# A change to a kernel

A Trainium2 kernel in Tile for eight cores. Each change is traced through the code before it is run; then its result is given, and at the end why.

## The inputs

From the reference program:

~~~python
kernel_name = 'mk_adj_ffn_d1_adj_r2_e09bed'
~~~

The reference program's inputs, by name, type and shape, before any split over the cores:

~~~text
x: bfloat16 [128, 128, 256]
adj: bfloat16 [128, 128]
L0_gnn_Wq: bfloat16 [256, 256]
L0_gnn_bq: bfloat16 [256]
L0_gnn_Wk: bfloat16 [256, 256]
L0_gnn_bk: bfloat16 [256]
L0_gnn_Wv: bfloat16 [256, 256]
L0_gnn_bv: bfloat16 [256]
L0_gnn_Wo: bfloat16 [256, 256]
L0_gnn_bo: bfloat16 [256]
L0_ffn_Wg: bfloat16 [256, 8]
L0_ffn_bg: bfloat16 [8]
L0_ffn_W1: bfloat16 [8, 256, 384]
L0_ffn_b1: bfloat16 [8, 384]
L0_ffn_W2: bfloat16 [8, 384, 256]
L0_ffn_b2: bfloat16 [8, 256]
~~~

## The kernel

This version passes the check below. Parts that the changes do not touch are left out, as marked.

~~~python
import numpy as np
import concourse.bass as bass
from concourse import mybir
from concourse.replica_groups import get_cc_xor_peer_info
BF = mybir.dt.bfloat16
HF = mybir.dt.float16
F32 = mybir.dt.float32
I32 = mybir.dt.int32
U32 = mybir.dt.uint32
ALU = mybir.AluOpType
AF = mybir.ActivationFunctionType
AX = mybir.AxisListType
NB, D, NE, HID = 16, 256, 8, 384
SCALE = float(1.0 / np.sqrt(32.0))
DEN_SCALE = 2.0 ** -14
SEGS = [(0, 10), (10, 16)]
NSEG = len(SEGS)
CAPS = [(b - a) * 128 for a, b in SEGS]
BS = 128
W = D + 4
BIG = 1 << 20
NBLKS = [(2 * 128 * (b - a) - NE) // BS + NE for a, b in SEGS]
NBLK = max(NBLKS)
SEG_OF = [s for s, (a, b) in enumerate(SEGS) for _ in range(a, b)]
CHUNKS = [[(t, t + 2) for t in range(a, b, 2)] for a, b in SEGS]
CHUNK_OF = [(t - t % 2, t - t % 2 + 2) for t in range(NB)]
CLAMPED = "every table entry is clamped on the vector engine to the range given here"
FLAGGED = "the flag is 128 less a sum of 128 zeros and ones"
ROWS = [NE * c + 256 for c in CAPS]
def input_shard_spec():
    return {"x": (("core_a", "core_b", "hbm"), None, None)}
def kernel(tc, ins, outs):
# ... lines 33 to 36 left out
    with contextlib.ExitStack() as st:
        st.enter_context(nc.allow_low_precision(reason="integer-valued indices and counts"))
        cst = st.enter_context(tc.sbuf_pool(name="cst", bufs=1))
        wk = st.enter_context(tc.sbuf_pool(name="wk", bufs=2))
        fk = st.enter_context(tc.sbuf_pool(name="fk", bufs=3))
        ast = st.enter_context(contextlib.ExitStack())
        pa = ast.enter_context(tc.psum_pool(name="pa", bufs=1))
        pn = pa.tile([128, 512], F32, name="pn")
        pxp = pa.tile([128, 2, D], F32, name="pxp")
        ptp = pa.tile([128, 512], HF, name="ptp")
        prr = pn[:, 320:512]
        ast2 = st.enter_context(contextlib.ExitStack())
        pas = ast2.enter_context(tc.psum_pool(name="pas", bufs=1))
        pq = pas.tile([128, 512], F32, name="pq")
        psc = [pas.tile([128, 2, 2, 128], F32, name=f"psc{r}") for r in range(4)]
        x_sb = cst.tile([128, NB, D], BF, name="x_sb")
        wq = cst.tile([128, 2, D], BF, name="wq")
        wkk = cst.tile([128, 2, D], BF, name="wkk")
        wv = cst.tile([128, 2, D], BF, name="wv")
        wo = cst.tile([128, 2, D], BF, name="wo")
        wg = cst.tile([128, 2, NE], BF, name="wg")
        w1 = cst.tile([128, NE * 2 * HID], BF, name="w1")
        w2 = cst.tile([128, NE * 3 * D], BF, name="w2")
        adj = cst.tile([128, 128], BF, name="adj")
        brow = cst.tile([8, 128], BF, name="brow")
        b1r = cst.tile([NE, HID], BF, name="b1r")
        bo_row = cst.tile([1, D], BF, name="bo_row")
        bg_row = cst.tile([128, NE], BF, name="bg_row")
# ... lines 65 to 82 left out
        b2all = cst.tile([128, NE * D], BF, name="b2all")
        zt = cst.tile([128, 2 * W], HF, name="zt")
        nc.vector.memset(zt[:].bitcast(F32), 0.0)
        ztv = zt[:].bitcast(I32).rearrange("p (a w) -> p a w", a=2)
        xn2a = cst.tile([128, NB, W], HF, name="xn2a")
        xn2i = xn2a[:].bitcast(I32)
        xg = [nc.dram_tensor(f"xg{s}", (ROWS[s], W), HF) for s in range(NSEG)]
        yg = [nc.dram_tensor(f"yg{s}", (2 * CAPS[s], D), HF) for s in range(NSEG)]
        def clear(s):
            k = ROWS[s] // 256
            for k0 in range(0, k, 8):
                k1 = min(k, k0 + 8)
                nc.sync.dma_start(out=xg[s][256 * k0:256 * k1, :].rearrange("(k p a) d -> p k (a d)", p=128, a=2),
                                  in_=zt[:].unsqueeze(1).to_broadcast([128, k1 - k0, 2 * W]))
        def late_loads(dep):
            nc.gpsimd.tensor_copy(w1[:, 0:1], dep)
            nc.gpsimd.tensor_copy(w2[:, 0:1], dep)
            nc.gpsimd.tensor_copy(b2all[:, 0:1], dep)
            index_columns()
            clear(0)
            nc.sync.dma_start(out=w1[:].rearrange("p (e c n) -> p e c n", e=NE, c=2), in_=g("ffn_W1").rearrange("e (c p) n -> p e c n", p=128))
            nc.sync.dma_start(out=w2[:].rearrange("p (e c n) -> p e c n", e=NE, c=3), in_=g("ffn_W2").rearrange("e (c p) n -> p e c n", p=128))
            nc.sync.dma_start(out=b2all[:], in_=g("ffn_b2").rearrange("(o e) n -> o (e n)", o=1).to_broadcast([128, NE * D]))
            clear(1)
        idh = cst.tile([128, 128], HF, name="idh")
        idb = cst.tile([128, 128], BF, name="idb")
# ... lines 109 to 112 left out
        mhalf = cst.tile([128, 4], F32, name="mhalf")
        nc.gpsimd.memset(mhalf[:], -0.5)
        row1 = cst.tile([128, 128], HF, name="row1")
        nc.gpsimd.memset(row1[:], 0.0)
        nc.gpsimd.memset(row1[0:1, :], 1.0)
        bo_f = cst.tile([128, D], HF, name="bo_f")
        nc.gpsimd.memset(bo_f[:], 0.0)
        mb = cst.tile([128, 128], BF, name="mb")
        big = 1e9 / SCALE
        nc.vector.tensor_scalar(out=mb[:], in0=adj[:], scalar1=big, scalar2=-big, op0=ALU.mult, op1=ALU.add)
        ones_h = cst.tile([128, 128], HF, name="ones_h")
        nc.gpsimd.memset(ones_h[:], 1.0)
        tri = cst.tile([128, 128], HF, name="tri")
        nc.gpsimd.affine_select(out=tri[:], in_=ones_h[:], pattern=[[1, 128]], compare_op=ALU.is_gt,
                                fill=0.0, base=0, channel_multiplier=-1)
        iota_e = cst.tile([128, NE], F32, name="iota_e")
        iota_i = cst.tile([128, 64], I32, name="iota_i")
        nc.gpsimd.iota(iota_i[:, 0:NE], pattern=[[1, NE]], base=0, channel_multiplier=0)
        nc.vector.tensor_copy(iota_e[:], iota_i[:, 0:NE])
        iota_b = cst.tile([128, NBLK], F32, name="iota_b")
        nc.gpsimd.iota(iota_i[:, 8:8 + NBLK], pattern=[[1, NBLK]], base=0, channel_multiplier=0)
        nc.vector.tensor_copy(iota_b[:], iota_i[:, 8:8 + NBLK])
        iota_p = cst.tile([128, 1], F32, name="iota_p")
# ... lines 136 to 138 left out
        for sg in range(NSEG):
            ebase = cst.tile([128, NE], F32, name=f"ebase{sg}")
            nc.vector.tensor_scalar(out=ebase[:], in0=iota_e[:], scalar1=float(CAPS[sg]), scalar2=None, op0=ALU.mult)
            ebases.append(ebase)
        b256 = cst.tile([128, NBLK], F32, name="b256")
        nc.vector.tensor_scalar(out=b256[:], in0=iota_b[:], scalar1=float(BS), scalar2=None, op0=ALU.mult)
        i256 = cst.tile([128, max(CAPS) // BS], F32, name="i256")
        nc.vector.tensor_scalar(out=i256[:], in0=iota_b[:, 0:max(CAPS) // BS], scalar1=float(BS), scalar2=None, op0=ALU.mult)
        le8 = cst.tile([128, NE, NE], F32, name="le8")
        nc.vector.tensor_tensor(out=le8[:], in0=iota_e[:].unsqueeze(1).to_broadcast([128, NE, NE]),
                                in1=iota_e[:].unsqueeze(2).to_broadcast([128, NE, NE]), op=ALU.is_le)
        bT = cst.tile([128, 8], F32, name="bT")
# ... lines 151 to 153 left out
        bvT = cst.tile([128, 2], BF, name="bvT")
# ... lines 155 to 159 left out
        def index_columns():
            nc.gpsimd.memset(ztv[:, :, 0:1], BIG)
            nc.gpsimd.memset(ztv[:, :, W // 2 - 1:W // 2], BIG)
            for sg, (a, b) in enumerate(SEGS):
                for k, col in ((1, 0), (0, W // 2 - 1)):
                    nc.gpsimd.iota(xn2i[:, a:b, col:col + 1], pattern=[[128, b - a], [0, 1]], base=k * CAPS[sg], channel_multiplier=1)
        x1 = cst.tile([128, NB, D], F32, name="x1")
        oh = cst.tile([128, NB, 2, NE], HF, name="oh")
        posi = cst.tile([128, NB, 2], I32, name="posi")
        gt = cst.tile([128, NB, 2], F32, name="gt")
        mvall = cst.tile([128, NB, 2], F32, name="mvall")
        mxs = cst.tile([128, NB, 8], F32, name="mxs")
        xn = cst.tile([128, NB, D], HF, name="xn")
        v = cst.tile([128, 8, 8, 33], HF, name="v")
        nc.gpsimd.memset(v[:, :, :, 32:33], DEN_SCALE)
        def rstd(mv, n, nm):
            rs = wk.tile([128, n], F32, name="rs" + nm)
            ve = wk.tile([128, n], F32, name="ve" + nm)
            nc.vector.tensor_scalar(out=ve[:], in0=mv[:, :, 1], scalar1=1e-5, scalar2=None, op0=ALU.add)
            nc.gpsimd.tensor_tensor(out=rs[:], in0=ve[:], in1=mhalf[:, 0:n], op=ALU.pow)
            return rs
        mv1, rs1 = {}, {}
        def run(*gs):
            gs = list(gs)
            while gs:
                for x in list(gs):
                    if next(x, 0) == 0:
                        gs.remove(x)
        def seq(*gs):
            for x in gs:
                yield from x
        def ln1_stats(n):
            q, j = n // 4, n % 4
            if j == 0:
                mv1[q] = wk.tile([128, 4, 2], F32, name="mva", bufs=3)
            stt = wk.tile([128, 6], F32, name="stta", bufs=4)
            nc.vector.bn_stats(out=stt[:], in_=x_sb[:, n, :])
            yield 1
            nc.vector.bn_aggr(out=mv1[q][:, j, :], in_=stt[:])
        def ln1_fin(q):
            rs1[q] = rstd(mv1[q], 4, "a")
        def ln1_apply(q):
            for j in range(4):
                nc.vector.tensor_scalar(out=xn[:, 4 * q + j, :], in0=x_sb[:, 4 * q + j, :], scalar1=mv1[q][:, j, 0:1],
                                        scalar2=rs1[q][:, j:j + 1], op0=ALU.subtract, op1=ALU.mult)
                yield 1
        qkv = {}
        def qkv_group(q, bk=None):
            xnT = wk.tile([128, 2, 512], HF, name="xnT")
            qT = wk.tile([128, 2, 512], HF, name="qT")
            kT = wk.tile([128, 2, 512], HF, name="kT")
            qkv[q] = (qT, kT)
            bk = bk or [pq[:]] * 6
            def tr(c):
                for j in range(4):
                    nc.tensor.transpose(ptp[:, 128 * j:128 * j + 128], xn[:, 4 * q + j, 128 * c:128 * c + 128], idh[:])
                nc.vector.tensor_copy(xnT[:, c, :], ptp[:])
            def proj_qk(w, dst, b0, c):
                po = bk[b0 + c]
                for k in range(2):
                    nc.tensor.matmul(po, w[:, k, 128 * c:128 * c + 128], xnT[:, k, :], start=(k == 0), stop=(k == 1))
                nc.scalar.activation(dst[:, c, :], po, AF.Identity, bias=bT[:, b0 + c:b0 + c + 1])
            def proj_v(jj):
                po = bk[4 + jj]
                for j in range(2):
                    for k in range(2):
                        nc.tensor.matmul(po[:, D * j:D * j + D], xnT[:, k, 128 * (2 * jj + j):128 * (2 * jj + j) + 128], wv[:, k, :],
                                         start=(k == 0), stop=(k == 1))
                vs = 4 * (q % 2) + 2 * jj
                nc.scalar.copy(v[:, vs:vs + 2, :, 0:32], po.rearrange("p (j h d) -> p j h d", j=2, h=8))
# ... lines 230 to 232 left out
        def scores(u):
# ... lines 234 to 238 left out
            E_ = wk.tile([128, 4, 2, 2, 128], BF, name="E_")
# ... lines 240 to 251 left out
        def attnv_mm(u, b):
            E_ = Es[u]
            for c in range(2):
                for r in range(4):
                    h = 4 * c + r
                    nc.tensor.matmul(nm[:, h, :], E_[:, r, b, c, :], v[:, (2 * u + b) % 8, h, :], start=True, stop=True)
        def attnv_n(u, b):
            if b == 0:
                ans[u] = wk.tile([128, 2, 8, 32], HF, name="an")
            rec = wk.tile([128, 8], F32, name="rec")
            nc.vector.reciprocal(rec[:], nm[:, :, 32])
            nc.vector.scalar_tensor_tensor(out=ans[u][:, b], in0=nm[:, :, 0:32], scalar=DEN_SCALE,
                                           in1=rec[:].unsqueeze(2).to_broadcast([128, 8, 32]), op0=ALU.mult, op1=ALU.mult)
        mv2s, xn2s, rss, aTs = {}, {}, {}, {}
        tpj = ptp[:].rearrange("p (j c n) -> p j c n", j=2, c=2)
        def proj_t(u):
            an = ans[u]
            for j in range(2):
                for c in range(2):
                    nc.tensor.transpose(tpj[:, j, c, :], an[:, j, 4 * c:4 * c + 4, :].rearrange("p h d -> p (h d)"), idh[:])
        def proj_e(u):
            aT = wk.tile([128, 2, 2, 128], HF, name="aT")
            nc.vector.tensor_copy(aT[:], tpj)
            aTs[u] = aT
        def proj_x(u):
            nc.tensor.matmul(pxp[:], idb[:], x_sb[:, 2 * u:2 * u + 2, :], start=True, stop=False, skip_group_check=True)
            nc.tensor.matmul(pxp[:], row1[:], bo_f[:].unsqueeze(1).to_broadcast([128, 2, D]), start=False, stop=False, skip_group_check=True)
        def proj_o(u):
            aT = aTs.pop(u)
            for j in range(2):
                for c in range(2):
                    nc.tensor.matmul(pxp[:, j, :], aT[:, j, c, :], wo[:, c, :], start=False, stop=(j == 1 and c == 1), skip_group_check=True)
            nc.scalar.copy(x1[:, 2 * u:2 * u + 2, :], pxp[:])
        def ln2_stats(u):
            mv = mvall[:, 2 * u:2 * u + 2, :]
            mv2s[u] = mv
            stt = wk.tile([128, 2, 6], F32, name="sttb")
            for j in range(2):
                nc.vector.bn_stats(out=stt[:, j, :], in_=x1[:, 2 * u + j, :])
                yield 1
            for j in range(2):
                nc.vector.bn_aggr(out=mv[:, j, :], in_=stt[:, j, :])
                yield 1
            rss[u] = rstd(mv, 2, "b")
        def ln2_apply(u):
            mv, rs = mv2s.pop(u), rss.pop(u)
            xn2 = xn2a[:, 2 * u:2 * u + 2, 2:2 + D]
            for j in range(2):
                nc.vector.tensor_scalar(out=xn2[:, j, :], in0=x1[:, 2 * u + j, :], scalar1=mv[:, j, 0:1],
                                        scalar2=rs[:, j:j + 1], op0=ALU.subtract, op1=ALU.mult)
            xn2s[u] = xn2
        def route_t(u):
            xn2 = xn2s[u]
            tp = ptp[:].rearrange("p (c j n) -> p c j n", c=2, j=2)
            for c in range(2):
                for j in range(2):
                    nc.tensor.transpose(tp[:, c, j, :], xn2[:, j, 128 * c:128 * c + 128], idh[:])
        def route_e(u):
            xn2T = wk.tile([128, 2, 256], HF, name="xn2T")
            nc.vector.tensor_copy(xn2T[:], ptp[:].rearrange("p (c n) -> p c n", c=2))
            xn2s[u, "T"] = xn2T
        def route_r(u):
            xn2T = xn2s.pop((u, "T"))
            rp = pxp[:, 0, 0:16].rearrange("p (j e) -> p j e", j=2)
            for j in range(2):
                for c in range(2):
                    nc.tensor.matmul(rp[:, j, :], xn2T[:, c, 128 * j:128 * j + 128], wg[:, c, :],
                                     start=(c == 0), stop=(c == 1), skip_group_check=True)
        acc_prev = [None]
        As = {}
        def route_top(u):
            t = 2 * u
            rp = pxp[:, 0, 0:16].rearrange("p (j e) -> p j e", j=2)
            s = wk.tile([128, 2, NE], F32, name="s")
            nc.vector.tensor_tensor(out=s[:], in0=rp, in1=bg_row[:].unsqueeze(1).to_broadcast([128, 2, NE]), op=ALU.add)
            yield 1
            ix = wk.tile([128, 2, 8], U32, name="ix")
# ... lines 329 to 334 left out
            ixf = wk.tile([128, 2, 2], F32, name="ixf")
# ... lines 336 to 340 left out
            A = wk.tile([128, 2, NE], HF, name="A")
            nc.vector.tensor_tensor(out=A[:], in0=oh[:, t:t + 2, 0, :], in1=oh[:, t:t + 2, 1, :], op=ALU.add)
            As[u] = A
        def route_rank(u):
            t = 2 * u
            A = As.pop(u)
            rk = prr[:, 0:16].rearrange("p (j e) -> p j e", j=2)
            first = t == SEGS[SEG_OF[t]][0]
            for j in range(2):
                nc.tensor.matmul(rk[:, j, :], tri[:], A[:, j, :], start=True, stop=(first and j == 0), skip_group_check=True)
                if not first:
                    nc.tensor.matmul(rk[:, j, :], ones_h[:], acc_prev[0][:], start=False, stop=(j == 0), skip_group_check=True)
                if j == 1:
                    nc.tensor.matmul(rk[:, j, :], ones_h[:], A[:, 0, :], start=False, stop=True, skip_group_check=True)
            acc = wk.tile([128, NE], HF, name="acc", bufs=3)
            nc.vector.tensor_tensor(out=acc[:], in0=A[:, 0, :], in1=A[:, 1, :], op=ALU.add)
            if not first:
                nc.vector.tensor_tensor(out=acc[:], in0=acc[:], in1=acc_prev[0][:], op=ALU.add)
            acc_prev[0] = acc
        def route_pos(u):
            t = 2 * u
            rk = prr[:, 0:16].rearrange("p (j e) -> p j e", j=2)
            rkb = wk.tile([128, 2, NE], F32, name="rkb")
            nc.vector.tensor_tensor(out=rkb[:], in0=rk, in1=ebases[SEG_OF[t]][:].unsqueeze(1).to_broadcast([128, 2, NE]), op=ALU.add)
            yield 1
            tmp = wk.tile([128, 2, 2, NE], F32, name="tmp")
            nc.vector.tensor_tensor(out=tmp[:], in0=oh[:, t:t + 2], in1=rkb[:].unsqueeze(2).to_broadcast([128, 2, 2, NE]), op=ALU.mult)
            yield 1
            nc.vector.tensor_reduce(out=posi[:, t:t + 2, :], in_=tmp[:], axis=AX.X, op=ALU.add)
        def scatter(u, j):
            t = 2 * u
            seg = SEG_OF[t]
            for k, c0 in ((0, 2), (1, 0)):
                inst = nc.gpsimd.indirect_dma_start(
                    out=xg[seg][:, :], out_offset=bass.IndirectOffsetOnAxis(ap=posi[:, t + j, k:k + 1], axis=0),
                    in_=xn2a[:, t + j, c0:c0 + D + 2], in_offset=None, element_offset=c0)
                tc.declare_no_dep(inst.ins, group=f"sc{seg}", reason="scatters write distinct rows")
                tc.add_to_no_dep_group(f"sc{seg}", inst.ins)
        def gates(seg):
            a, b = SEGS[seg]
            TPS = b - a
            d12 = wk.tile([128, TPS], F32, name=f"d12{seg}", bufs=1)
            nc.vector.tensor_tensor(out=d12[:], in0=mxs[:, a:b, 1], in1=mxs[:, a:b, 0], op=ALU.subtract)
            ge = wk.tile([128, TPS], F32, name=f"ge{seg}", bufs=1)
            nc.scalar.activation(ge[:], d12[:], AF.Exp)
            gp = wk.tile([128, TPS], F32, name=f"gp{seg}", bufs=1)
            nc.vector.tensor_scalar(out=gp[:], in0=ge[:], scalar1=1.0, scalar2=None, op0=ALU.add)
            nc.vector.reciprocal(gt[:, a:b, 0], gp[:])
            nc.vector.tensor_tensor(out=gt[:, a:b, 1], in0=gt[:, a:b, 0], in1=ge[:], op=ALU.mult)
        def table(seg, tabs):
            cp = prr[:, 32:40]
            nc.tensor.matmul(cp, ones_h[:], acc_prev[0][:], start=True, stop=True, skip_group_check=True)
            n256, NBLK, CAP = CAPS[seg] // BS, NBLKS[seg], CAPS[seg]
            gtm = wk.tile([128, NE, n256], F32, name=f"gtm{seg}", bufs=1)
            nc.vector.tensor_tensor(out=gtm[:], in0=cp.unsqueeze(2).to_broadcast([128, NE, n256]),
                                    in1=i256[:, 0:n256].unsqueeze(1).to_broadcast([128, NE, n256]), op=ALU.is_gt)
            nbk = wk.tile([128, NE], F32, name="nbk")
            nc.vector.tensor_reduce(out=nbk[:], in_=gtm[:], axis=AX.X, op=ALU.add)
            lm = wk.tile([128, NE, NE], F32, name="lm")
            nc.vector.tensor_tensor(out=lm[:], in0=le8[:], in1=nbk[:].unsqueeze(1).to_broadcast([128, NE, NE]), op=ALU.mult)
            ends = wk.tile([128, NE], F32, name="ends")
            nc.vector.tensor_reduce(out=ends[:], in_=lm[:], axis=AX.X, op=ALU.add)
            geb = wk.tile([128, NBLK, NE], F32, name=f"geb{seg}", bufs=1)
            nc.vector.tensor_tensor(out=geb[:], in0=iota_b[:, 0:NBLK].unsqueeze(2).to_broadcast([128, NBLK, NE]),
                                    in1=ends[:].unsqueeze(1).to_broadcast([128, NBLK, NE]), op=ALU.is_ge)
            ebk = wk.tile([128, NBLK], F32, name=f"ebk{seg}", bufs=1)
            nc.vector.tensor_reduce(out=ebk[:], in_=geb[:], axis=AX.X, op=ALU.add)
            voff = wk.tile([128, NE], F32, name="voff")
            nc.vector.tensor_scalar(out=voff[:], in0=nbk[:], scalar1=-float(BS), scalar2=float(CAP), op0=ALU.mult, op1=ALU.add)
            nc.vector.tensor_tensor(out=geb[:], in0=geb[:], in1=voff[:].unsqueeze(1).to_broadcast([128, NBLK, NE]), op=ALU.mult)
            off = wk.tile([128, NBLK], F32, name=f"off{seg}", bufs=1)
            nc.vector.tensor_reduce(out=off[:], in_=geb[:], axis=AX.X, op=ALU.add)
            nc.vector.tensor_tensor(out=off[:], in0=off[:], in1=b256[:, 0:NBLK], op=ALU.add)
            tbl = wk.tile([1, 3, NBLK], I32, name=f"tbl{seg}", bufs=1)
            nc.vector.tensor_scalar(out=tbl[:, 0, :], in0=off[0:1, :], scalar1=float(NE * CAP), scalar2=None, op0=ALU.min)
            nc.vector.tensor_scalar(out=tbl[:, 1, :], in0=ebk[0:1, :], scalar1=float(NE - 1), scalar2=768.0, op0=ALU.min, op1=ALU.mult)
            nc.vector.tensor_scalar(out=tbl[:, 2, :], in0=ebk[0:1, :], scalar1=float(NE - 1), scalar2=float(D), op0=ALU.min, op1=ALU.mult)
            ohb = wk.tile([NE, NBLK], BF, name=f"ohb{seg}", bufs=1)
            nc.vector.tensor_scalar(out=ohb[:], in0=ebk[0:NE, :], scalar1=iota_p[0:NE, :], scalar2=None, op0=ALU.is_equal)
            yield 1
            bps = prr[:, 48:48 + 3 * NBLK].rearrange("p (c b) -> p c b", c=3)
            for c in range(3):
                nc.tensor.matmul(bps[:, c, :], b1r[:, 128 * c:128 * c + 128], ohb[:], start=True, stop=True, skip_group_check=True)
            yield 1
            bias = wk.tile([128, 3, NBLK], F32, name=f"bias{seg}", bufs=1)
            nc.vector.tensor_copy(bias[:], bps)
            _, offs = nc.values_load_multi_w_load_instructions(tbl[0:1, 0, :], engines=[mybir.EngineType.SP], min_val=0, max_val=NE * CAP,
                skip_runtime_bounds_check_because=CLAMPED)
            tabs.append((offs, tbl, bias))
            yield 1
            gates(seg)
        def table_regs(offs, tbl, bias, eng=mybir.EngineType.DVE):
            _, wofs = nc.values_load_multi_w_load_instructions(tbl[0:1, 1, :], engines=[mybir.EngineType.PE], min_val=0, max_val=(NE - 1) * 768,
                skip_runtime_bounds_check_because=CLAMPED)
            _, eids = nc.values_load_multi_w_load_instructions(tbl[0:1, 2, :], engines=[eng], min_val=0, max_val=(NE - 1) * D,
                skip_runtime_bounds_check_because=CLAMPED)
            return offs, wofs, eids, bias
        xTs, hTs, dis = {}, {}, {}
        xbs = {}
        def blk_ld(seg, b, offs):
            xb = fk.tile([128, W], HF, name=f"xb{seg}", bufs=8 if seg == 0 else NBLKS[1])
            nc.sync.dma_start(out=xb[:], in_=xg[seg][bass.ds(offs[b], BS), :])
            xbs[seg, b] = xb
        def blk_x(pf, tbufs, seg, b, offs, wofs, eids, bias):
            xb = xbs.pop((seg, b))
            tp = pf.tile([128, 2, 128], HF, name="tpb", bufs=tbufs)
            for c in range(2):
                nc.tensor.transpose(tp[:, c, :], xb[:, 2 + 128 * c:130 + 128 * c], idh[:])
            xT = fk.tile([128, 2, 128], HF, name="xT", bufs=5)
            nc.vector.tensor_copy(xT[:], tp[:])
            xi = xb[:].bitcast(I32)
            di = fk.tile([128, 1], I32, name="di", bufs=6)
            nc.vector.scalar_tensor_tensor(out=di[:], in0=xi[:, 0:1], scalar=float(BIG), in1=xi[:, W // 2 - 1:W // 2],
                                           op0=ALU.subtract, op1=ALU.add)
            xTs[seg, b] = xT
            dis[seg, b] = di
        def dyn(w, base, reg, n):
            return w[:, base:base + (NE - 1) * 768 + n][:, bass.ds(reg, n)]
        def blk_h(pf, hbufs, seg, b, offs, wofs, eids, bias):
            xT = xTs.pop((seg, b))
            ps = pf.tile([128, 3, 128], F32, name="ps1", bufs=hbufs)
            for c in range(3):
                for k in range(2):
                    nc.tensor.matmul(ps[:, c, :], dyn(w1, k * HID + 128 * c, wofs[b], 128), xT[:, k, :],
                                     start=(k == 0), stop=(k == 1))
            hT = fk.tile([128, 3, 128], HF, name="hT", bufs=4)
            for c in range(3):
                nc.scalar.activation(hT[:, c, :], ps[:, c, :], AF.Gelu, bias=bias[:, c, b:b + 1])
            hTs[seg, b] = hT
        def blk_y(pf, ybufs, seg, b, offs, wofs, eids, bias):
            hT = hTs.pop((seg, b))
            yp = pf.tile([128, D], F32, name="yp", bufs=ybufs)
            for c in range(3):
                nc.tensor.matmul(yp[:], hT[:, c, :], dyn(w2, c * D, wofs[b], D), start=(c == 0), stop=(c == 2 and seg == 0))
            yb = fk.tile([128, D], HF, name="yb", bufs=8)
            if seg == 0:
                nc.vector.tensor_tensor(out=yb[:], in0=yp[:], in1=b2all[:, bass.ds(eids[b], D)], op=ALU.add)
            else:
                nc.tensor.matmul(yp[:], row1[:], b2all[:, bass.ds(eids[b], D)], start=False, stop=True)
                nc.scalar.copy(yb[:], yp[:])
            inst = nc.gpsimd.indirect_dma_start(
                out=yg[seg][:, :], out_offset=bass.IndirectOffsetOnAxis(ap=dis.pop((seg, b))[:], axis=0),
                in_=yb[:], in_offset=None, bounds_check=2 * CAPS[seg] - 1, oob_is_err=False)
            tc.declare_no_dep(inst.ins, group=f"yc{seg}", reason="every token's two results are distinct rows")
            tc.add_to_no_dep_group(f"yc{seg}", inst.ins)
        def blocks(pf, bufs, seg, b0, b1, tab, lead=2):
            for i in range(b0, b1 + lead):
                if seg == 0 and i == b0:
                    for b in range(b0, min(b0 + 7, b1)):
                        blk_ld(seg, b, tab[0])
                elif seg == 0 and i + 6 < b1:
                    blk_ld(seg, i + 6, tab[0])
                if i < b1:
                    blk_x(pf, bufs[0], seg, i, *tab)
                if b0 <= i - lead + 1 < b1:
                    blk_h(pf, bufs[1], seg, i - lead + 1, *tab)
                if b0 <= i - lead < b1:
                    blk_y(pf, bufs[2], seg, i - lead, *tab)
                    yield 1
        obs = {}
        ysd = {}
        def fetch(c0, c1):
            seg = SEG_OF[c0]
            a = c0 - SEGS[seg][0]
            rows = yg[seg][:, :].rearrange("(k t p) d -> k p t d", k=2, p=128)
            ysd[c0] = []
            for k in range(2):
                y = fk.tile([128, c1 - c0, D], HF, name=f"y{k}", bufs=4)
                (nc.scalar if seg else nc.sync).dma_start(out=y[:], in_=rows[k][:, a:a + c1 - c0, :])
                ysd[c0].append(y)
        def combine(t):
            c0, c1 = CHUNK_OF[t]
            if t == c0:
                obs[c0] = x_sb[:, c0:c1, :]
            ys = ysd[c0]
            nc.vector.scalar_tensor_tensor(out=x1[:, t, :], in0=ys[0][:, t - c0, :], scalar=gt[:, t, 0:1], in1=x1[:, t, :],
                                           op0=ALU.mult, op1=ALU.add)
            nc.vector.scalar_tensor_tensor(out=obs[c0][:, t - c0, :], in0=ys[1][:, t - c0, :], scalar=gt[:, t, 1:2], in1=x1[:, t, :],
                                           op0=ALU.mult, op1=ALU.add)
            if t == c1 - 1:
                send(c0)
        def send(c0):
            dst, recv = landing[c0], sems[c0]
            for arm in tc.SwitchCoreId([mybir.EngineType.Pool]):
                rank = arm.logical % 8
                if rank:
                    peer = get_cc_xor_peer_info(arm.logical, rank, node_id_4=arm.node_id_4)
                    cc.remote_dma(dst[:, rank - 1], obs[c0], remote_sem=recv, pid=peer.peer_pid, routing_id=peer.peer_routing_id,
                                  dma_engine_mask=peer.peer_dma_mask)
                else:
                    cc.wait_entry_barrier(synchronizes=[dst[:]])
                    inc = 0
# ... lines 533 to 536 left out
        def store(c0, c1):
            for arm in tc.SwitchCoreId([mybir.EngineType.SP]):
                if arm.logical % 8 == 0:
                    for r in range(8):
                        src = landing[c0][:, r - 1] if r else obs[c0]
                        nc.sync.dma_start(out=out[16 * r + c0:16 * r + c1].rearrange("b t d -> t b d"), in_=src)
        def attention_flag():
            ok = wk.tile([128, NB], F32, name="ok", bufs=1)
            nc.vector.tensor_scalar(out=ok[:], in0=mvall[:, :, 1], scalar1=-1.0, scalar2=None, op0=ALU.is_lt)
            okm = wk.tile([128, 1], HF, name="okm", bufs=1)
            nc.vector.tensor_reduce(out=okm[:], in_=ok[:], axis=AX.X, op=ALU.min)
            nc.tensor.matmul(prr[:, 160:161], ones_h[:], okm[:], start=True, stop=True, skip_group_check=True)
            fl = wk.tile([1, 1], I32, name="fl", bufs=1)
            nc.vector.tensor_scalar(out=fl[:], in0=prr[0:1, 160:161], scalar1=-1.0, scalar2=128.0, op0=ALU.mult, op1=ALU.add)
            return fl
        def exact_path():
            for sg in range(NSEG):
                clear(sg)
                n = 2 * CAPS[sg] // 256
                ztz = wk.tile([128, 2, 512], HF, name="qT")
                nc.vector.memset(ztz[:].bitcast(F32), 0.0)
                nc.sync.dma_start(out=yg[sg][:, :].rearrange("(k p a) d -> p k (a d)", p=128, a=2),
                                  in_=ztz[:, 0:1, :].to_broadcast([128, n, 512]))
            nc.vector.memset(gt[:], 0.0)
            b1T = wk.tile([128, 3, NE], F32, name="b1T", bufs=1)
            if True:
                bk = [pn, ptp, pxp]
                pt = bk[1][:, 0:256].rearrange("p (c n) -> p c n", c=2)
                ptb = bk[1][:].bitcast(BF)[:, 0:256]
                pp = bk[0][:, 0:256].rearrange("p (c n) -> p c n", c=2)
                pS = bk[0][:, 256:384]
# ... lines 568 to 570 left out
                idf = wk.tile([128, 128], F32, name="idf", bufs=1)
# ... lines 572 to 575 left out
                with tc.For_i(0, NB, 1) as i:
                    at = lambda t: t[:, bass.ds(i, 1), :].rearrange("p o d -> p (o d)")
                    xi = wk.tile([128, 2, 512], HF, name="xnT")
                    nc.vector.tensor_copy(xi[:, 0, 0:D], at(xn))
                    for c in range(2):
                        nc.tensor.transpose(pt[:, c, :], xi[:, 0, 128 * c:128 * c + 128], idh[:])
                    xT = fk.tile([128, 2, 128], HF, name="xT", bufs=5)
                    nc.vector.tensor_copy(xT[:], pt)
                    qk = []
                    for w, nm_, b0 in ((wq, "qT", 0), (wkk, "kT", 2)):
                        tf = wk.tile([128, 2, 512], HF, name=nm_)
                        f = tf[:].rearrange("p c n -> p (c n)").bitcast(F32)[:, 0:256].rearrange("p (c n) -> p c n", c=2)
                        for c in range(2):
                            for k in range(2):
                                nc.tensor.matmul(pp[:, c, :], w[:, k, 128 * c:128 * c + 128], xT[:, k, :], start=(k == 0), stop=(k == 1))
                            nc.scalar.activation(f[:, c, :], pp[:, c, :], AF.Identity, bias=bT[:, b0 + c:b0 + c + 1])
                        qk.append(f)
                    vt = wk.tile([128, 2, 8, 32], HF, name="an")
                    vf = vt[:].rearrange("p a h d -> p (a h d)").bitcast(F32)
                    for k in range(2):
                        nc.tensor.matmul(po, xT[:, k, :], wv[:, k, :], start=(k == 0), stop=(k == 1))
                    nc.vector.tensor_copy(vf, po)
                    sA = wk.tile([128, 4, 2, 2, 128], BF, name="E_")
                    sf = sA[:].rearrange("p a b c n -> p (a b c n)").bitcast(F32)
                    sB = wk.tile([128, 4, 2, 2, 128], BF, name="E_")
                    pf_ = sB[:].rearrange("p a b c n -> p (a b c n)").bitcast(F32)
                    mx = wk.tile([128, 3, 8], F32, name="mxx")
                    for h in range(8):
                        c, r = h // 4, h % 4
                        sh = sf[:, 128 * h:128 * h + 128]
                        nc.tensor.matmul(pS, qk[0][32 * r:32 * r + 32, c, :], qk[1][32 * r:32 * r + 32, c, :], start=True, stop=True)
                        nc.vector.tensor_tensor(out=sh, in0=pS, in1=mb[:], op=ALU.add)
                        nc.vector.tensor_reduce(out=mx[:, 0, h:h + 1], in_=sh, axis=AX.X, op=ALU.max)
                        nc.vector.tensor_scalar(out=sh, in0=sh, scalar1=mx[:, 0, h:h + 1], scalar2=None, op0=ALU.subtract)
                        nc.scalar.activation(sh, sh, AF.Exp, scale=SCALE)
                        nc.vector.tensor_reduce(out=mx[:, 1, h:h + 1], in_=sh, axis=AX.X, op=ALU.add)
                        nc.vector.reciprocal(mx[:, 2, h:h + 1], mx[:, 1, h:h + 1])
                        nc.vector.tensor_scalar(out=sh, in0=sh, scalar1=mx[:, 2, h:h + 1], scalar2=None, op0=ALU.mult)
                        nc.tensor.transpose(pT, sh, idf[:])
                        nc.vector.tensor_copy(pf_[:, 128 * h:128 * h + 128], pT)
                        nc.tensor.matmul(po[:, 32 * h:32 * h + 32], pf_[:, 128 * h:128 * h + 128], vf[:, 32 * h:32 * h + 32],
                                         start=True, stop=True, skip_group_check=True)
                    av = wk.tile([128, 2, 2, 128], BF, name="aT")
                    nc.vector.tensor_copy(av[:, 0].rearrange("p c n -> p (c n)"), po)
                    for c in range(2):
                        nc.tensor.transpose(ptb[:, 128 * c:128 * c + 128], av[:, 0, c, :], idb[:])
                    nc.vector.tensor_copy(av[:, 1].rearrange("p c n -> p (c n)"), ptb[:, 0:256])
                    nc.tensor.matmul(py, row1[:], bo_f[:], start=True, stop=False)
                    for c in range(2):
                        nc.tensor.matmul(py, av[:, 1, c, :], wo[:, c, :], start=False, stop=(c == 1))
                    nc.vector.tensor_tensor(out=at(x1), in0=py, in1=at(x_sb), op=ALU.add)
                    stt = wk.tile([128, 6], F32, name="stx")
                    nc.vector.bn_stats(out=stt[:], in_=at(x1))
                    mv = wk.tile([128, 1, 2], F32, name="mvx")
                    nc.vector.bn_aggr(out=mv[:, 0, :], in_=stt[:])
                    rs = rstd(mv, 1, "x")
                    xn2 = fk.tile([128, D], HF, name="yb", bufs=8)
                    nc.vector.tensor_scalar(out=xn2[:], in0=at(x1), scalar1=mv[:, 0, 0:1], scalar2=rs[:], op0=ALU.subtract, op1=ALU.mult)
                    for c in range(2):
                        nc.tensor.transpose(pt[:, c, :], xn2[:, 128 * c:128 * c + 128], idh[:])
                    x2T = fk.tile([128, 2, 128], HF, name="xT", bufs=5)
                    nc.vector.tensor_copy(x2T[:], pt)
                    for k in range(2):
                        nc.tensor.matmul(po[:, 0:NE], x2T[:, k, :], wg[:, k, :], start=(k == 0), stop=(k == 1))
                    lg = wk.tile([128, NE], F32, name="lgx")
                    nc.vector.tensor_tensor(out=lg[:], in0=po[:, 0:NE], in1=bg_row[:], op=ALU.add)
                    m8 = wk.tile([128, NE], F32, name="m8x")
                    nc.vector.max(out=m8[:], in_=lg[:])
                    ix = wk.tile([128, NE], U32, name="ixx")
                    nc.vector.max_index(out=ix[:], in_max=m8[:], in_values=lg[:])
                    ixf = wk.tile([128, 2], F32, name="ixfx")
                    nc.vector.tensor_copy(ixf[:], ix[:, 0:2])
                    gg = wk.tile([128, 3], F32, name="ggx")
                    nc.vector.tensor_tensor(out=gg[:, 0:1], in0=m8[:, 1:2], in1=m8[:, 0:1], op=ALU.subtract)
                    nc.scalar.activation(gg[:, 1:2], gg[:, 0:1], AF.Exp)
                    nc.vector.tensor_scalar(out=gg[:, 2:3], in0=gg[:, 1:2], scalar1=1.0, scalar2=None, op0=ALU.add)
                    nc.vector.reciprocal(gg[:, 0:1], gg[:, 2:3])
                    nc.vector.tensor_tensor(out=gg[:, 1:2], in0=gg[:, 0:1], in1=gg[:, 1:2], op=ALU.mult)
                    we = wk.tile([128, 2, NE], F32, name="wex")
                    for k in range(2):
                        nc.vector.tensor_scalar(out=we[:, k, :], in0=iota_e[:], scalar1=ixf[:, k:k + 1], scalar2=gg[:, k:k + 1],
                                                op0=ALU.is_equal, op1=ALU.mult)
                    nc.vector.tensor_tensor(out=we[:, 0, :], in0=we[:, 0, :], in1=we[:, 1, :], op=ALU.add)
                    for e in range(NE):
                        hT = fk.tile([128, 3, 128], HF, name="hT", bufs=4)
                        for c in range(3):
                            for k in range(2):
                                o = e * 768 + k * HID + 128 * c
                                nc.tensor.matmul(pS, w1[:, o:o + 128], x2T[:, k, :], start=(k == 0), stop=(k == 1))
                            nc.scalar.activation(hT[:, c, :], pS, AF.Gelu, bias=b1T[:, c, e:e + 1])
                        for c in range(3):
                            o = e * 768 + c * D
                            nc.tensor.matmul(py, hT[:, c, :], w2[:, o:o + D], start=(c == 0), stop=(c == 2))
                        yt = wk.tile([128, 2, 8, 32], HF, name="an")
                        yf = yt[:].rearrange("p a h d -> p (a h d)").bitcast(F32)
                        nc.vector.tensor_tensor(out=yf, in0=py, in1=b2all[:, D * e:D * e + D], op=ALU.add)
                        nc.vector.scalar_tensor_tensor(out=at(x1), in0=yf, scalar=we[:, 0, e:e + 1], in1=at(x1), op0=ALU.mult, op1=ALU.add)
        for i in range(14):
            nc.tensor.matmul(pq[:], zt[:, 0:128], zt[:, 0:512], start=True, stop=True)
        run(*[ln1_stats(n) for n in range(4)])
        ln1_fin(0)
        run(ln1_apply(0))
        ms = st.enter_context(contextlib.ExitStack())
        ms.enter_context(tc.manual_schedule(engines={mybir.EngineType.PE, mybir.EngineType.Activation, mybir.EngineType.DVE, mybir.EngineType.Pool}))
        bank = lambda t: t[:].rearrange("p b c n -> p (b c n)")
        g0 = qkv_group(0, [pq[:], pn[:], pxp[:].rearrange("p a n -> p (a n)"), bank(psc[3]), pq[:], pn[:]])
        for i, f in enumerate(g0[:6]):
            f()
            if i == 2:
                late_loads(qkv[0][0][:, 0, 0:1])
        scores(0)
        for f in g0[6:]:
            f()
        run(*[ln1_stats(n) for n in range(4, 8)])
        ln1_fin(1)
        run(*[ln1_stats(n) for n in range(8, 12)])
        run(ln1_apply(1))
        ln1_fin(2)
        mkqkv = lambda gq: qkv_group(gq, [pq[:], pn[:], pq[:], pq[:], pn[:], pq[:]]) if gq < NB // 4 else [lambda: None] * 8
        pcn = mkqkv(1)
        for f in pcn[:3]:
            f()
        tabs, gens = [], []
        NPRE = 12
        NU = NB // 2
        pc = []
        nop = lambda: None
        def step(lst):
            for ge in list(lst):
                if next(ge, 0) == 0:
                    lst.remove(ge)
        none = lambda: iter(())
        for u in range(NU + 3):
            if u == NU:
                ms.close()
                ast2.close()
            gq = u // 2 + 1
            even = u % 2 == 0
# ... lines 714 to 741 left out
            if live(u - 2):
                route_t(u - 2)
            run(route_pos(u - 3) if live(u - 3) else none(), ln2_stats(u - 1) if live(u - 1) else none())
            if live(u - 2):
                route_e(u - 2)
            if live(u - 3):
                scatter(u - 3, 0)
                scatter(u - 3, 1)
            (pcn[3] if even else pc[6])()
            if live(u - 2):
                route_r(u - 2)
            (pcn[4] if even else pc[7])()
            fill = none()
            if not even and gq + 2 < NB // 4:
                fill = seq(*[ln1_stats(4 * (gq + 2) + i) for i in range(4)])
            elif even and gq + 1 < NB // 4:
                fill = ln1_apply(gq + 1)
            run(route_top(u - 2) if live(u - 2) else none(), fill)
            if not even and gq + 2 < NB // 4:
                ln1_fin(gq + 2)
            (pcn[5] if even else pcn[2])()
            if live(u - 3) and any(2 * (u - 3) + 2 == b for _, b in SEGS):
                gens.append(table(SEG_OF[2 * (u - 3)], tabs))
            step(gens)
        while gens:
            step(gens)
        flag = attention_flag()
        tabs[0] = table_regs(*tabs[0])
        bad = nc.values_load(flag[0:1, 0:1], min_val=0, max_val=128, skip_runtime_bounds_check_because=FLAGGED)
        pf = ast2.enter_context(tc.psum_pool(name="pf", bufs=1, reuse_waits="tile"))
        FB = (1, 2, 2)
        run(blocks(pf, FB, 0, 0, NPRE, tabs[0]))
        with tc.If(bad > 0):
            exact_path()
        ms = st.enter_context(contextlib.ExitStack())
        ms.enter_context(tc.manual_schedule(engines={mybir.EngineType.PE, mybir.EngineType.Activation, mybir.EngineType.DVE, mybir.EngineType.Pool, mybir.EngineType.SP}))
        nxt = 0
        for i, _ in enumerate(blocks(pf, FB, 0, NPRE, NBLKS[0], tabs[0], 3)):
            while i >= 3 and nxt < min(NBLKS[1], 2 * (i - 2)):
                blk_ld(1, nxt, tabs[1][0])
                nxt += 1
        for b in range(nxt, NBLKS[1]):
            blk_ld(1, b, tabs[1][0])
        tabs[1] = table_regs(*tabs[1], eng=mybir.EngineType.PE)
        firsts = [a for ch in CHUNKS for a, _ in ch]
        landing = {a: cst.tile([128, 7, b - a, D], BF, name=f"ev{a}") for ch in CHUNKS for a, b in ch}
        cc = st.enter_context(tc.collective(replica_groups=[list(range(8))], shared_outs=[landing[a][:] for a in firsts], sems=len(firsts)))
        sems = dict(zip(firsts, cc.sems))
        done = []
        def steps(seg):
            chs = CHUNKS[seg]
            for c in chs[:2]:
                fetch(*c)
            yield 1
            for i, c in enumerate(chs):
                if i + 2 < len(chs):
                    fetch(*chs[i + 2])
                for t in range(*c):
                    combine(t)
                    yield 1
                done.append(c)
        prev = steps(0)
        for b, _ in enumerate(blocks(pf, FB, 1, 0, NBLKS[1], tabs[1], 3)):
            if b > 0 and next(prev, 0) == 0 or len(done) > 1:
                if done:
                    store(*done.pop(0))
        run(prev)
        ms.close()
        for _ in steps(1):
            if done:
                store(*done.pop(0))
        while done:
            store(*done.pop(0))
~~~

## The check

Each version is built for the chip and then run in the instruction-level simulator with its race detector on. The run must end, and the outputs must be finite and agree with the reference within bounds. A version can fail by a data race, a semaphore race, a deadlock, NaN or inf, wrong values, a read of memory that it has not written, or a refusal by the build. The simulator fills memory that was never written with NaN and refuses most reads of bytes that still belong to an earlier tile. Tile gives a tile its slot at its first write; tiles of one tag take their slots in the order in which the code first writes them, while other ready work may be reordered; a deadlock over slots is found when the kernel is built.

## Change 1, to the kernel above

~~~diff
--- before.py
+++ after.py
@@ -435,19 +435,20 @@
             _, eids = nc.values_load_multi_w_load_instructions(tbl[0:1, 2, :], engines=[eng], min_val=0, max_val=(NE - 1) * D,
                 skip_runtime_bounds_check_because=CLAMPED)
             return offs, wofs, eids, bias
-        xTs, hTs, dis = {}, {}, {}
+        xTs, hTs, dis, pfs = {}, {}, {}, []
         xbs = {}
         def blk_ld(seg, b, offs):
             xb = fk.tile([128, W], HF, name=f"xb{seg}", bufs=8 if seg == 0 else NBLKS[1])
             nc.sync.dma_start(out=xb[:], in_=xg[seg][bass.ds(offs[b], BS), :])
             xbs[seg, b] = xb
-        def blk_x(pf, tbufs, seg, b, offs, wofs, eids, bias):
+        def blk_x(tp, seg, b, offs, wofs, eids, bias):
             xb = xbs.pop((seg, b))
-            tp = pf.tile([128, 2, 128], HF, name="tpb", bufs=tbufs)
+            if tp is None:
+                tp = pfs[0].tile([128, 2, 128], HF, name="tpb")[:]
             for c in range(2):
                 nc.tensor.transpose(tp[:, c, :], xb[:, 2 + 128 * c:130 + 128 * c], idh[:])
             xT = fk.tile([128, 2, 128], HF, name="xT", bufs=5)
-            nc.vector.tensor_copy(xT[:], tp[:])
+            nc.vector.tensor_copy(xT[:], tp)
             xi = xb[:].bitcast(I32)
             di = fk.tile([128, 1], I32, name="di", bufs=6)
             nc.vector.scalar_tensor_tensor(out=di[:], in0=xi[:, 0:1], scalar=float(BIG), in1=xi[:, W // 2 - 1:W // 2],
@@ -456,9 +457,10 @@
             dis[seg, b] = di
         def dyn(w, base, reg, n):
             return w[:, base:base + (NE - 1) * 768 + n][:, bass.ds(reg, n)]
-        def blk_h(pf, hbufs, seg, b, offs, wofs, eids, bias):
+        def blk_h(ps, seg, b, offs, wofs, eids, bias):
             xT = xTs.pop((seg, b))
-            ps = pf.tile([128, 3, 128], F32, name="ps1", bufs=hbufs)
+            if ps is None:
+                ps = pfs[0].tile([128, 3, 128], F32, name="ps1", bufs=2)[:]
             for c in range(3):
                 for k in range(2):
                     nc.tensor.matmul(ps[:, c, :], dyn(w1, k * HID + 128 * c, wofs[b], 128), xT[:, k, :],
@@ -467,35 +469,38 @@
             for c in range(3):
                 nc.scalar.activation(hT[:, c, :], ps[:, c, :], AF.Gelu, bias=bias[:, c, b:b + 1])
             hTs[seg, b] = hT
-        def blk_y(pf, ybufs, seg, b, offs, wofs, eids, bias):
+        def blk_y(yp, seg, b, offs, wofs, eids, bias):
             hT = hTs.pop((seg, b))
-            yp = pf.tile([128, D], F32, name="yp", bufs=ybufs)
+            if yp is None:
+                yp = pfs[0].tile([128, D], F32, name="yp", bufs=2)[:]
             for c in range(3):
-                nc.tensor.matmul(yp[:], hT[:, c, :], dyn(w2, c * D, wofs[b], D), start=(c == 0), stop=(c == 2 and seg == 0))
+                nc.tensor.matmul(yp, hT[:, c, :], dyn(w2, c * D, wofs[b], D), start=(c == 0), stop=(c == 2 and seg == 0))
             yb = fk.tile([128, D], HF, name="yb", bufs=8)
             if seg == 0:
-                nc.vector.tensor_tensor(out=yb[:], in0=yp[:], in1=b2all[:, bass.ds(eids[b], D)], op=ALU.add)
+                nc.vector.tensor_tensor(out=yb[:], in0=yp, in1=b2all[:, bass.ds(eids[b], D)], op=ALU.add)
             else:
-                nc.tensor.matmul(yp[:], row1[:], b2all[:, bass.ds(eids[b], D)], start=False, stop=True)
-                nc.scalar.copy(yb[:], yp[:])
+                nc.tensor.matmul(yp, row1[:], b2all[:, bass.ds(eids[b], D)], start=False, stop=True)
+                nc.scalar.copy(yb[:], yp)
             inst = nc.gpsimd.indirect_dma_start(
                 out=yg[seg][:, :], out_offset=bass.IndirectOffsetOnAxis(ap=dis.pop((seg, b))[:], axis=0),
                 in_=yb[:], in_offset=None, bounds_check=2 * CAPS[seg] - 1, oob_is_err=False)
             tc.declare_no_dep(inst.ins, group=f"yc{seg}", reason="every token's two results are distinct rows")
             tc.add_to_no_dep_group(f"yc{seg}", inst.ins)
-        def blocks(pf, bufs, seg, b0, b1, tab, lead=2):
-            for i in range(b0, b1 + lead):
-                if seg == 0 and i == b0:
-                    for b in range(b0, min(b0 + 7, b1)):
+        wide = []
+        def blocks(seg, tab, lead=3):
+            n = NBLKS[seg]
+            for i in range(n + lead):
+                if seg == 0:
+                    for b in range(0 if i == 0 else i + 6, min(i + 7, n)):
                         blk_ld(seg, b, tab[0])
-                elif seg == 0 and i + 6 < b1:
-                    blk_ld(seg, i + 6, tab[0])
-                if i < b1:
-                    blk_x(pf, bufs[0], seg, i, *tab)
-                if b0 <= i - lead + 1 < b1:
-                    blk_h(pf, bufs[1], seg, i - lead + 1, *tab)
-                if b0 <= i - lead < b1:
-                    blk_y(pf, bufs[2], seg, i - lead, *tab)
+                if i < n:
+                    blk_x(ptp[:, 0:256].rearrange("p (c n) -> p c n", c=2) if wide and i % 2 else None, seg, i, *tab)
+                if 0 <= i - lead + 1 < n:
+                    b = i - lead + 1
+                    blk_h(pn[:, 0:384].rearrange("p (c n) -> p c n", c=3) if wide and b % 3 == 2 else None, seg, b, *tab)
+                if 0 <= i - lead < n:
+                    b = i - lead
+                    blk_y(pxp[:, 0, :] if wide and b % 3 == 2 else None, seg, b, *tab)
                     yield 1
         obs = {}
         ysd = {}
@@ -558,6 +563,11 @@
                 nc.sync.dma_start(out=yg[sg][:, :].rearrange("(k p a) d -> p k (a d)", p=128, a=2),
                                   in_=ztz[:, 0:1, :].to_broadcast([128, n, 512]))
             nc.vector.memset(gt[:], 0.0)
+            for xb in xbs.values():
+                for col in (0, W // 2 - 1):
+                    nc.vector.memset(xb[:].bitcast(I32)[:, col:col + 1], BIG)
+            for di in dis.values():
+                nc.vector.memset(di[:], BIG)
             b1T = wk.tile([128, 3, NE], F32, name="b1T", bufs=1)
             if True:
                 bk = [pn, ptp, pxp]
@@ -579,8 +589,8 @@
                     nc.vector.tensor_copy(xi[:, 0, 0:D], at(xn))
                     for c in range(2):
                         nc.tensor.transpose(pt[:, c, :], xi[:, 0, 128 * c:128 * c + 128], idh[:])
-                    xT = fk.tile([128, 2, 128], HF, name="xT", bufs=5)
-                    nc.vector.tensor_copy(xT[:], pt)
+                    xT = wk.tile([128, 2, 256], HF, name="xn2T")[:, :, 0:128]
+                    nc.vector.tensor_copy(xT, pt)
                     qk = []
                     for w, nm_, b0 in ((wq, "qT", 0), (wkk, "kT", 2)):
                         tf = wk.tile([128, 2, 512], HF, name=nm_)
@@ -629,12 +639,12 @@
                     mv = wk.tile([128, 1, 2], F32, name="mvx")
                     nc.vector.bn_aggr(out=mv[:, 0, :], in_=stt[:])
                     rs = rstd(mv, 1, "x")
-                    xn2 = fk.tile([128, D], HF, name="yb", bufs=8)
-                    nc.vector.tensor_scalar(out=xn2[:], in0=at(x1), scalar1=mv[:, 0, 0:1], scalar2=rs[:], op0=ALU.subtract, op1=ALU.mult)
+                    xn2 = wk.tile([128, 2, 2, 128], HF, name="aT")[:].rearrange("p a c n -> p (a c n)")[:, 0:D]
+                    nc.vector.tensor_scalar(out=xn2, in0=at(x1), scalar1=mv[:, 0, 0:1], scalar2=rs[:], op0=ALU.subtract, op1=ALU.mult)
                     for c in range(2):
                         nc.tensor.transpose(pt[:, c, :], xn2[:, 128 * c:128 * c + 128], idh[:])
-                    x2T = fk.tile([128, 2, 128], HF, name="xT", bufs=5)
-                    nc.vector.tensor_copy(x2T[:], pt)
+                    x2T = wk.tile([128, 2, 256], HF, name="xn2T")[:, :, 0:128]
+                    nc.vector.tensor_copy(x2T, pt)
                     for k in range(2):
                         nc.tensor.matmul(po[:, 0:NE], x2T[:, k, :], wg[:, k, :], start=(k == 0), stop=(k == 1))
                     lg = wk.tile([128, NE], F32, name="lgx")
@@ -657,7 +667,7 @@
                                                 op0=ALU.is_equal, op1=ALU.mult)
                     nc.vector.tensor_tensor(out=we[:, 0, :], in0=we[:, 0, :], in1=we[:, 1, :], op=ALU.add)
                     for e in range(NE):
-                        hT = fk.tile([128, 3, 128], HF, name="hT", bufs=4)
+                        hT = wk.tile([128, 2, 512], HF, name="xnT")[:].rearrange("p c n -> p (c n)")[:, 0:384].rearrange("p (c n) -> p c n", c=3)
                         for c in range(3):
                             for k in range(2):
                                 o = e * 768 + k * HID + 128 * c
@@ -768,16 +778,17 @@
         flag = attention_flag()
         tabs[0] = table_regs(*tabs[0])
         bad = nc.values_load(flag[0:1, 0:1], min_val=0, max_val=128, skip_runtime_bounds_check_because=FLAGGED)
-        pf = ast2.enter_context(tc.psum_pool(name="pf", bufs=1, reuse_waits="tile"))
-        FB = (1, 2, 2)
-        run(blocks(pf, FB, 0, 0, NPRE, tabs[0]))
-        with tc.If(bad > 0):
-            exact_path()
-        ms = st.enter_context(contextlib.ExitStack())
-        ms.enter_context(tc.manual_schedule(engines={mybir.EngineType.PE, mybir.EngineType.Activation, mybir.EngineType.DVE, mybir.EngineType.Pool, mybir.EngineType.SP}))
+        pf = st.enter_context(tc.psum_pool(name="pf", bufs=1, reuse_waits="tile"))
+        pfs.append(pf)
         nxt = 0
-        for i, _ in enumerate(blocks(pf, FB, 0, NPRE, NBLKS[0], tabs[0], 3)):
-            while i >= 3 and nxt < min(NBLKS[1], 2 * (i - 2)):
+        for i, _ in enumerate(blocks(0, tabs[0])):
+            if i == NPRE:
+                with tc.If(bad > 0):
+                    exact_path()
+                ms = st.enter_context(contextlib.ExitStack())
+                ms.enter_context(tc.manual_schedule(engines={mybir.EngineType.PE, mybir.EngineType.Activation, mybir.EngineType.DVE, mybir.EngineType.Pool, mybir.EngineType.SP}))
+                wide.append(1)
+            while i >= NPRE + 3 and nxt < min(NBLKS[1], 2 * (i - NPRE - 2)):
                 blk_ld(1, nxt, tabs[1][0])
                 nxt += 1
         for b in range(nxt, NBLKS[1]):
@@ -801,7 +812,7 @@
                     yield 1
                 done.append(c)
         prev = steps(0)
-        for b, _ in enumerate(blocks(pf, FB, 1, 0, NBLKS[1], tabs[1], 3)):
+        for b, _ in enumerate(blocks(1, tabs[1])):
             if b > 0 and next(prev, 0) == 0 or len(done) > 1:
                 if done:
                     store(*done.pop(0))
~~~

### Trace

1. The hunks, in order.
- `pfs` list: `blk_x`, `blk_h`, `blk_y` take a ready PSUM view or None. None allocates `tpb` (pool default 1), `ps1` (2) or `yp` (2) from `pfs[0]`.
- `blocks(seg, tab, lead=3)`: one generator for all blocks of a segment. Once `wide` is filled, it alternates with views of `ptp`, `pn`, `pxp`.
- `exact_path`: memsets columns 0 and 129 of waiting `xb` tiles and every waiting `di` to `BIG`.
- `exact_path` loop: `xT`/`x2T` move to wk tag `xn2T`, `xn2` to `aT`, `hT` to `xnT`.
- Driver: `pf` is entered in `st`. The `If` and manual schedule open inside the segment 0 loop at `i == NPRE`.
- Segment 1 driver: new call signature.

2. Which branch runs? `attention_flag` computes `mvall[:, :, 1] < -1.0`. A variance is not negative, so `ok` is 0, the sum is 0, and `fl` is 0·(-1)+128 = 128. `bad > 0` holds for finite data, so `exact_path` is executed and its state handling matters.

3. Loads by hand. Constants: `NBLKS[0]` = 2552//128+8 = 27; `NBLKS[1]` = 1528//128+8 = 19. At inner i=0, `range(0, min(7,27))` loads 0..6; at i=1, `range(7,8)` loads 7; at i=15 it loads 21; at i=20 it loads 26; at i=21, `range(27,27)` is empty. Each block is loaded once before its `blk_x`. Live `xb0` tiles peak at 7 of 8 slots.

4. Pipeline slots. At i, x makes block i, h consumes i-2, y consumes i-3. Thus `xT` holds at most 3 of 5, `hT` 2 of 4, `di` 4 of 6. At the last trip, i=29, y takes block 26; at i=28, h takes 26. Neither dictionary is popped early. In program order every slot's former user precedes its next first write, so no cycle forms.

5. State at the branch. Enumerate value 12 is yielded after y(12), at inner i=15. Then `xTs` holds 14 and 15, `hTs` holds 13, `dis` holds 13, 14, 15, and `xbs` holds 16..21. No segment 1 load has run, since that needs `i >= NPRE + 3`.

6. Do blocks 13..21 corrupt the cleared `yg[0]` after the exact path? For 13..15, `nc.vector.memset(di[:], BIG)` replaces the destinations. For 16..21, both index columns become 2^20, and `di` computes (2^20 - 2^20) + 2^20 = 2^20, exact in fp32. `bounds_check=2 * CAPS[seg] - 1` is 2559 with `oob_is_err=False`, so the rows are dropped. Blocks 22..26 load cleared rows, whose `zt` columns are `BIG` too. Every late block is therefore dropped.

7. Blocks 0..12 scattered before the branch. The clearing write of `yg` comes from `nc.sync.dma_start(out=yg[sg]...` and is not in group `yc0`; the no-dependency declaration concerns the scatters among themselves. Tile thus orders the clear after them and later scatters after the clear. `gt` is zeroed and `yg` is zero, so `combine` yields `x1` plus zero.

8. Can the memset of `xb` meet the incoming load? Both name the same tile, so the write-after-write is tracked, and the `scalar_tensor_tensor` of 16, which reads the two columns, comes after the memset as a tracked read. Columns 0 and 129 in int32 are bytes 0..3 and 516..519 of a 520-byte row, in range and aligned. The payload, halves 2..257, is not touched.

9. Exact-path tiles. `xn2T` gives `xT` then `x2T`: two allocations for two slots per trip, and `xT` is last read at the value matmul, well before the next trip. `aT` gives `av` then `xn2`; `av` is last read in the `py` matmuls. `xnT` gives `xi` then eight `hT`; `xi` is read only by the two transposes, and each `hT` is dead after its w2 matmuls. Nine allocations rotate over two slots, and the For_i back edge is a full barrier.

10. Shapes there. `[:, :, 0:128]` of [128,2,256] gives [128,2,128], matching `pt`. `p (a c n)` sliced to D is [128,256]. The `xnT` view is 384 of 1024 halves as (3,128). All remain HF, and the operands at `hT[:, c, :]`, `xT[:, k, :]` are contiguous 128. The earlier holders of these wk tags were consumed: `xn2s.pop`, `aTs.pop`. Live `fk` tiles across the branch no longer share tags with the exact path. Parts of `exact_path` are left out; the definitions of `po`, `py`, `pT` among them only name parts of PSUM.

11. PSUM banks. `pn`, `pxp`, `ptp` take 1 each; `pas` shows `pq` and four `psc`, 5 in all, freed by `ast2.close()`. `pf` needs 1+2+2 = 5. The sum is 8 of 8. `pf` in `st` is opened after `ast`, so it closes before `pa`; the order on exit is sound.

12. Do the wide views collide with live data? `pn` last held ranks, `bps` and the flag at column 320+160. `bias` was copied out, and `fl` was computed before the register load; `while gens` finishes both tables first. `ptp` and `pxp` last serve routing or `exact_path`. Subsequent accesses name the same tiles, so Tile tracks the reuse.

13. Flags within the views. `pn[:, 0:384]` receives three successive groups, each k=0 start and k=1 stop. A later start clears bits but leaves finished data, as the Trainium skill's PSUM page states. `pxp[:, 0, :]` has a single group over c (plus `row1` in segment 1), opened by `start=(c == 0)`. No other group is open in that bank. `ptp[:, 0:256]` takes transposes of even HF runs, aligned.

14. Does a matmul writing c=1 of `pn` meet a Gelu reading c=0? All six matmuls precede the activations in code, and Tile serializes same-bank pairs of two engines within a tensor. The next `pn` use is three blocks later and waits for the reads. The same closes `pxp` against the DVE add or ACT copy, and `ptp` against the DVE copy.

15. Rotation with wide on. First wide trip, inner i=16: x(16) uses `tpb`, h(14) uses `pn` since 14%3 is 2, y(13) uses `yp`. At i=17: x uses `ptp`, h(15) `ps1`, y(14) `pxp`. The y/h views are distinct banks from each other. Blocks between rotate the two-slot tags in order.

16. Segment 1 prefetch. The former counter i' equals i-12, so 2·(i'-2) equals `2 * (i - NPRE - 2)`. The first is i=15, two loads; the rest follow after the loop. All 19 exist before `blocks(1, ...)`, with 19 slots.

17. Python scope and interface. `i` in the generator is its own local. `ms` is assigned at i=12 and later closed. Views lack `[:]` where AP is passed, and None paths add it, so `tensor_copy(xT[:], tp)` and `matmul(yp, ...)` get APs.

18. Weighing. No certain or schedule-dependent fault emerged. The riskiest new access is the in-flight block state across the branch, closed by the `di` and `xb` memsets to `BIG`. A residual doubt is how the builder carries rotating tiles through the `If`. The forecast is that the version will pass.

Verdict before the run: it passes the check (chance of passing: 82 in 100).

### Result

The version passed the check.

## Why change 1 passed

A near version deadlocked:

~~~text
concourse.bass_interp.DeadlockException: Deadlock detected!
Tile hT_2352 (needed by I-2140, BassTileConditionalBlock from kernel.py::786) is waiting for a slot of tag 'hT' (without tag= or offset=, a tile's tag is its name) of pool 'fk' (bufs=4); only 1 of that tag's slots is held (by hT_2127), but this control-flow block can't start until as many are free as its body uses.
If the tiles on a line above must be live at the same time, raise bufs= for their tag or give some of them another tag.
Core 0, ins I-2483, InstDMACopy from kernel.py::442 deadlocked waiting for instruction I-2146, InstDMACopy from kernel.py::95 to complete in instruction I-2483
[cut]
~~~

From that version to this one:

~~~diff
--- before.py
+++ after.py
@@ -590,6 +590,6 @@
                     for c in range(2):
                         nc.tensor.transpose(pt[:, c, :], xi[:, 0, 128 * c:128 * c + 128], idh[:])
-                    xT = fk.tile([128, 2, 128], HF, name="xT", bufs=5)
-                    nc.vector.tensor_copy(xT[:], pt)
+                    xT = wk.tile([128, 2, 256], HF, name="xn2T")[:, :, 0:128]
+                    nc.vector.tensor_copy(xT, pt)
                     qk = []
                     for w, nm_, b0 in ((wq, "qT", 0), (wkk, "kT", 2)):
@@ -640,10 +640,10 @@
                     nc.vector.bn_aggr(out=mv[:, 0, :], in_=stt[:])
                     rs = rstd(mv, 1, "x")
-                    xn2 = fk.tile([128, D], HF, name="yb", bufs=8)
-                    nc.vector.tensor_scalar(out=xn2[:], in0=at(x1), scalar1=mv[:, 0, 0:1], scalar2=rs[:], op0=ALU.subtract, op1=ALU.mult)
+                    xn2 = wk.tile([128, 2, 2, 128], HF, name="aT")[:].rearrange("p a c n -> p (a c n)")[:, 0:D]
+                    nc.vector.tensor_scalar(out=xn2, in0=at(x1), scalar1=mv[:, 0, 0:1], scalar2=rs[:], op0=ALU.subtract, op1=ALU.mult)
                     for c in range(2):
                         nc.tensor.transpose(pt[:, c, :], xn2[:, 128 * c:128 * c + 128], idh[:])
-                    x2T = fk.tile([128, 2, 128], HF, name="xT", bufs=5)
-                    nc.vector.tensor_copy(x2T[:], pt)
+                    x2T = wk.tile([128, 2, 256], HF, name="xn2T")[:, :, 0:128]
+                    nc.vector.tensor_copy(x2T, pt)
                     for k in range(2):
                         nc.tensor.matmul(po[:, 0:NE], x2T[:, k, :], wg[:, k, :], start=(k == 0), stop=(k == 1))
@@ -668,5 +668,5 @@
                     nc.vector.tensor_tensor(out=we[:, 0, :], in0=we[:, 0, :], in1=we[:, 1, :], op=ALU.add)
                     for e in range(NE):
-                        hT = fk.tile([128, 3, 128], HF, name="hT", bufs=4)
+                        hT = wk.tile([128, 2, 512], HF, name="xnT")[:].rearrange("p c n -> p (c n)")[:, 0:384].rearrange("p (c n) -> p c n", c=3)
                         for c in range(3):
                             for k in range(2):
~~~

The new loop yields at `i == NPRE` with the pipeline full, so the tiles of blocks 13 to 21 stay live across `tc.If`. In the kernel before the change, `run(blocks(pf, FB, 0, 0, NPRE, tabs[0]))` drained everything first, so `exact_path` could share the `fk` tags `xT`, `yb` and `hT`.

The easiest break is slots. The near version kept those tags in the branch body. There `hTs` holds block 13, whose `blk_y` comes after the branch. The message names one `hT` held, `hT_2127`, of `bufs=4`, which is block 13's, the only one in `hTs`, and states the rule: the block cannot start until as many slots are free as its body uses. The body takes eight `hT` per trip, so it needs the four; the held one is freed only by code behind the branch. That is a cycle. The copy waiting for another copy is likely a later `xb` load behind the `clear` inside the blocked branch.

This version takes `hT` from `wk` tag `xnT`, `xT` and `x2T` from `xn2T`, and `xn2` from `aT`, whose printed earlier users finish before the branch. The message names only `hT`: blocks 14 and 15 hold two of the five `xT` slots and the near version's body takes two per trip, so by the stated rule that tag need not have blocked.

Stale destinations are closed by the `BIG` memsets on `xbs` and `dis`.

On a chip. No chip run of this version is shown, and a pass in the simulator leaves that open.

The trace in hindsight. The forecast was right. Step 10 decided it with "no longer share tags with the exact path", resting on step 5's count (`hTs` 13, `xTs` 14 and 15); it did not state the rule that a control-flow block needs its slots free before it starts. Step 4's ordering argument alone would have cleared the near version too.

Step 16 is false in "the rest follow after the loop": at i=24, `min(19, 2 * (24 - 14))` is 19, so all 19 loads are issued inside the loop and the trailing one is empty.

Step 12 is false in "`pn` last held ranks, `bps` and the flag": `exact_path` writes `pp` and `pS` in `pn` before the first wide view, and by step 2 it runs. The step's conclusion stands, because those accesses name the same tile.

The pass settles step 18's doubt about tiles carried through the `If`. The earlier holders of the `wk` tags and the PSUM names in step 10 rest partly on left-out lines.

To carry over. When a conditional block is moved into the middle of a software pipeline, list the tiles live across it and check that its body uses none of their tags in a way that needs the held slots, because the block starts only when as many slots are free as its body uses beyond those that its own tiles already hold.
